# A change to a kernel

A Trainium2 kernel in raw Bass. Each change is traced through the code before it is run; then its result is given, and at the end why.

## The inputs

The reference program's inputs, by name, type and shape:

~~~text
x: float32 [4, 512, 128]
ctx_1024: float32 [4, 77, 128]
itok_BxS_0_255: int32 [4, 512]
mask_BxSxS2_if1: int32 [4, 512, 77]
mask_BxS2_bk0: bool [4, 77]
mask_SxS2_bk1: bool [512, 77]
L0_xattn_Wq: float32 [128, 128]
L0_xattn_bq: float32 [128]
L0_xattn_Wk: float32 [128, 128]
L0_xattn_bk: float32 [128]
L0_xattn_Wv: float32 [128, 128]
L0_xattn_bv: float32 [128]
L0_ffn_ln_g: float32 [128]
L0_ffn_ln_b: float32 [128]
L0_ffn_attn_w: float32 [128, 128]
L0_ffn_attn_b: float32 [128]
L0_ffn_gate_w: float32 [128, 8]
L0_ffn_w1: float32 [8, 128, 512]
L0_ffn_b1: float32 [8, 512]
L0_ffn_w2: float32 [8, 512, 128]
L0_ffn_b2: float32 [8, 128]
L0_ffn_next_w: float32 [128, 128]
L0_ffn_next_b: float32 [128]
L1_xattn_Wqkv: float32 [128, 384]
L1_xattn_bqkv: float32 [384]
L1_xattn_Wo: float32 [128, 128]
L1_xattn_bo: float32 [128]
L1_ffn_gate_w: float32 [8, 128]
L1_ffn_gate_proj_w: float32 [8, 256, 128]
L1_ffn_up_proj_w: float32 [8, 256, 128]
L1_ffn_down_proj_w: float32 [8, 128, 256]
L2_xattn_Wq: float32 [128, 128]
L2_xattn_bq: float32 [128]
L2_xattn_Wk: float32 [128, 128]
L2_xattn_bk: float32 [128]
L2_xattn_Wv: float32 [128, 128]
L2_xattn_bv: float32 [128]
L2_xattn_Wo: float32 [128, 128]
L2_xattn_bo: float32 [128]
L2_ffn_weight_q: int8 [128, 128]
L2_ffn_weight_scale: float32 [128]
L2_ffn_bias: float32 [128]
L3_xattn_Wqkv: float32 [4, 384, 128]
L3_xattn_bqkv: float32 [4, 384]
L3_xattn_Wo: float32 [4, 128, 128]
L3_xattn_bo: float32 [4, 128]
L3_xattn_Wq_c: float32 [4, 128, 128]
L3_xattn_Wkv_c: float32 [4, 256, 128]
L3_xattn_Wo_c: float32 [4, 128, 128]
L3_xattn_Wg: float32 [4, 512, 128]
L3_xattn_Wu: float32 [4, 512, 128]
L3_xattn_Wd: float32 [4, 128, 512]
L3_xattn_n1: float32 [4, 128]
L3_xattn_n2: float32 [4, 128]
L3_xattn_n3: float32 [4, 128]
L3_xattn_nf: float32 [128]
L3_ffn_router_w: float32 [128, 8]
L3_ffn_router_b: float32 [8]
L3_ffn_expert_w: float32 [8, 128, 128]
L3_ffn_expert_b: float32 [8, 128]
~~~

## The kernel

This version passes the check below. Parts that the changes do not touch are left out, as marked.

~~~python
import numpy as np
import concourse.bass as bass
from concourse import mybir
from contextlib import ExitStack
from itertools import zip_longest
P = 128
B, S, D = 4, 512, 128
NI = S // P
NT = B * NI
SC = 77
SK = SC + SC % 2
MASK_W = (SC + 3) // 4
G, HG, HR = 4, 4, 32
PART = 8
MROW, KROW, QROW = 24, 26, 27
MASKED = HR + SC
# ... lines 17 to 32 left out
for _n, _w in (("ident", P), ("causal", P), ("cumul", P), ("cos", NI * 8), ("sin", NI * 8),
# ... lines 34 to 38 left out
SLOT_HEAD = [8 * (s // 8) + 2 * (s % HG) + s // HG % 2 for s in range(16)]
# ... lines 40 to 48 left out
class Table:
# ... lines 50 to 61 left out
    def step(self, name, by, events):
        n = self.count[name] = self.count.get(name, 0) + by
        for ev in events:
            self.value.setdefault(ev, {})[name] = n
            if ev[0] == "free" and ev[1] in self.slots:
                ring, at = self.slots[ev[1]]
                if ev[1] in self.full[ring]:
                    self.full[ring].remove(ev[1])
                    self.idle[ring].append(at)
        return n
    def slot(self, ring, tile):
        if tile not in self.slots:
            if not self.idle[ring]:
                self.idle[ring].append(self.slots[self.full[ring].pop(0)][1])
            at = self.idle[ring].pop(0)
            self.earlier[tile] = self.holds.get((ring, at))
            self.holds[ring, at] = tile
            self.slots[tile] = ring, at
            self.full[ring].append(tile)
        return self.slots[tile][1]
# ... lines 82 to 88 left out
    def made(self, name, *events):
        name = f"{self.engine}_{name}"
        self.latest = (name, self.table.step(name, 1, events))
        return self.table.sem(name), 1
# ... lines 93 to 108 left out
    def then_inc(self, *a):
        return self
# ... lines 111 to 130 left out
UNITS = [
    dict(dh=8, stream="x", v=0, masked="l0", alibi=False, proj=False, bias_o=False, rms=False, first=True),
    dict(dh=4, stream="x", v=2, masked="l1", alibi=False, proj=True, bias_o=False, rms=False, first=True),
    dict(dh=4, stream="x", v=3, masked="l1", alibi=False, proj=True, bias_o=True, rms=False, first=False),
    dict(dh=8, stream="x", v=5, masked="", alibi=True, proj=True, bias_o=True, rms=False, first=True),
] + [
    dict(dh=8, stream="y", v=3 * l + 1, masked="l3", alibi=False, proj=True, bias_o=False, rms=True, first=True)
    for l in range(NL)
]
LOAD_AFTER = {0: 2, 1: 3, 2: 4, 3: 5, 4: 6, 5: 7}
MASK_AFTER = {"l0": None, "l1": 0, "l3": 3}
def context_steps(n, b):
    return [[("kv_project", n, b)], [("kv_cut", n, b)], [("kv_spread", n, b, 0)], [("kv_spread", n, b, 2)]]
AHEAD = 3
CLEARS = 9
def cross_steps(n):
    u = UNITS[n]
    def prepare(b):
        query = [[("q_project", n, b)], [("q_cut", n, b)]]
        if n == 3:
            s = [[], [], []] if b == 1 else []
            s += [[("f1_add", b)], [("stats", "u", n, b)], [("apply", "u", n, b)], [], [("turn", "u", n, b)]] + query
            got = [[("gather", b + 1, i)] for i in range(NI)] if b + 1 < B else []
            return beside(s, [[]] * (6 if b == 1 else 3) + (got[:2] + [[]] * 2 + got[2:] if b == 0 else got))
        if n >= 4 and b == 0:
            project, split, *spread = context_steps(n, b)
            return in_rows(*zip((0, 2, 4, 7), sum([project, split] + spread, [])), (1, ("turn", "u", n, b)),
                           (5, query[0][0]), (9, query[1][0]))
        s = [[("stats", "u", n, b)]] if u["first"] else []
        first = [[("apply", "u", n, b)], [], [], [("turn", "u", n, b)]] if u["first"] else []
# ... lines 161 to 196 left out
    def route(b):
        return [[("stats", "g1", 0, b)], [("apply", "g1", 0, b)], [], [("turn", "g1", 0, b)], [("gate", b)],
# ... lines 199 to 201 left out
    def quantised(b):
        quantise = [("quantise", b, k) for k in range(3)]
        if b > 1:
            return [[[]]] * b + [
                in_rows((3, ("stats", "f2", 0, b)), (5, ("apply", "f2", 0, b)), *zip((7, 9, 11), quantise)),
                in_rows((1, ("turn", "f2", 0, b)), (3, ("f2_matmul", b)), (6, ("stats", "in", 0, b)), (10, ("apply", "in", 0, b)))]
        head = [[("stats", "f2", 0, b)], [("apply", "f2", 0, b)] + quantise]
        tail = [[], [], [("turn", "f2", 0, b)], [("f2_matmul", b)], [("stats", "in", 0, b)], [("apply", "in", 0, b)]]
        if b:
            return [head, tail]
        tail += [[("stats", "s", 0, b), ("variance", "s", 0, b)], [("apply", "s", 0, b)], [], [("turn", "s", 0, b)],
                 [("qkv", 0, b, 0)], [("qkv", 0, b, 1), ("bias_o", 0)]]
        return [head, tail, [[("rotate", 0, b, k)] for k in range(6)] + [[("cut_q", 0, b)], [("cut_k", 0, b)]]]
    if n == 3:
        items = [[prepare(b), scores(b), attend(b)] for b in range(B)]
        items[1][1] = beside(items[1][1], [[("clear", k)] for k in range(CLEARS)])
        for b, item in enumerate(items):
# ... lines 219 to 221 left out
    after = (lambda b: [route(b), send(b)]) if n == 2 else (lambda b: [])
# ... lines 223 to 230 left out
def self_steps(l):
    def normalise(b):
        return in_rows((6, ("stats", "s", l, b)), (8, ("variance", "s", l, b)), (12, ("apply", "s", l, b)))
    def project_in(b):
        return in_rows((0, ("turn", "s", l, b)), (4, ("qkv", l, b, 0)), (8, ("qkv", l, b, 1)))
    def rotate(b, *rows):
        return in_rows(*[(row, ("rotate", l, b, k)) for k, row in rows])
    def prepare(b, g):
        if (l, b, g) == (0, 0, 0):
            return in_rows((11, ("qk_turn", l, b, g)))
        if (l, b) == (0, 0) and g < 3:
            return beside(in_rows((8, ("qk_turn", l, b, g))),
                          in_rows((0, ("stats", "s", l, 1)), (2, ("variance", "s", l, 1)), (4, ("apply", "s", l, 1)),
                                  (8, ("turn", "s", l, 1)), (10, ("qkv", l, 1, 0)), (12, ("qkv", l, 1, 1)))
                          if g == 1 else rotate(1, *[(k, 3 * k) for k in range(5)]))
        if b == 0 and l:
            return beside(in_rows((8, ("qk_turn", l, b, g))),
                          [in_rows((4, ("turn", "s", l, 1)), (10, ("qkv", l, 1, 0))),
# ... lines 249 to 278 left out
    begin = in_rows((0, ("stats", "s", l, 0)), (0, ("variance", "s", l, 0)), (2, ("apply", "s", l, 0)), (4, ("turn", "s", l, 0)),
# ... lines 280 to 283 left out
    return begin, [turned], items
def program_order():
    every = cross_steps(0) + [[[]]]
    every[1][0] = beside(every[1][0], [[], [], [], [("mask_turn", "l0")]])
    first = [[[[("stats", "f0", 0, b)], [("apply", "f0", 0, b), ("stats", "f0", 1, b)], [("apply", "f0", 1, b)], [], [],
               [("turn", "f0", 0, b)], [("turn", "f0", 1, b)], [("f0_attn", b)]],
# ... lines 290 to 302 left out
    for l in range(NL):
# ... lines 304 to 312 left out
        every += [[[[("stats", "f3", l, b)], [("apply", "f3", l, b)], [], [("turn", "f3", l, b)]],
                   [[("f3_hidden", l, b, c)] for c in range(4)],
                   [[("f3_down", l, b, i)] for i in range(NI)] + [[("f3_add", l, b)]]] for b in range(B)]
    every += [[[[("stats", "m0", 0, b)], [("apply", "m0", 0, b), ("m_add", b)]],
               [[("stats", "m1", 0, b)], [("apply", "m1", 0, b)], [("turn", "m1", 0, b)]],
# ... lines 318 to 346 left out
        return ("q_project", 4 + k, b)
    return ("f3_hidden", NL - 1, b, 3)
def build(nc, io):
    F32, BF, I32, FR = mybir.dt.float32, mybir.dt.bfloat16, mybir.dt.int32, mybir.dt.float32r
    U8, I8 = mybir.dt.uint8, mybir.dt.int8
    ALU, ACT, AX = mybir.AluOpType, mybir.ActivationFunctionType, mybir.AxisListType
    ORDER = program_order()
    with ExitStack() as ctx:
        T = Table(nc, ctx)
        def sb(name, shape, dt=F32):
            return ctx.enter_context(nc.sbuf_tensor(name, shape, dt))
# ... lines 358 to 370 stand in the diff
        unit_w = bufs("unit_w", 2, lambda n: sb(f"unit_w{n}", [P, U_W]))
        att_w = bufs("att_w", 1, lambda n: sb("att_w", [P, L_ATT]))[0]
        ffn_w = bufs("ffn_w", 1, lambda n: sb("ffn_w", [P, L_FFN]))[0]
        x = sb("x", [P, NT, D])
        hT = sb("hT", [P, B, S])
        hn = bufs("hn", 2, lambda n: sb(f"hn{n}", [P, NI, D]))
        kx = sb("kx", [P, HG, G, B * SK], FR)
        vx = sb("vx", [P, B, 8 * VPAIR])
        q_g = bufs("q_g", 4, lambda n: sb(f"q_g{n}", [P, 2, S], FR))
# ... lines 380 to 386 stand in the diff
        alive = sb("alive", [P, NT])
        bias_q = bias_q_raw[:, :].bitcast(BF).rearrange("p (t k) -> p t k", t=NT)
        k_extra = bias_q_raw[:, 0:G * SK].rearrange("p (g k) -> p g k", g=G)
        qkv = sb("qkv", [P, NI, 3 * D])
        blank = qkv[:, 0, D:2 * D]
# ... lines 392 to 397 stand in the diff
        rows = sb("rows", [P, ROW_W])
        mats = sb("mats", [P, MAT_W])
        ub = sb("ub", [P, 8, G])
        ubs = sb("ubs", [P, 8, G])
        ctxT = sb("ctxT", [P, B, SK])
        expert_b = sb("expert_b", [E8, D])
        wq8_words = sb("wq8", [P, D // 4], I32)
        wqb = sb("wqb", [P, D], BF)
        moments = bufs("moments", 3, lambda n: sb(f"moments{n}", [P, NI * 9]))
        rstd = bufs("rstd", 3, lambda n: sb(f"rstd{n}", [P, NI]))
        f2_hid = bufs("f2_hid", 2, lambda n: A[:, 5120 + S * n:5120 + S * n + S].rearrange("p (i d) -> p i d", i=NI))
        f2_scale = bufs("f2_scale", 2, lambda n: sb(f"f2_scale{n}", [P, 2 * NI]))
        f2_q = bufs("f2_q", 1, lambda n: bias_q_raw[:, G * SK:G * SK + S // 2].bitcast(BF))
        recip = sb("recip", [P, NI * 2 * HG])
# ... lines 412 to 415 left out
        maxima = [sb(f"maxima{n}", [P, NI, HG]) for n in range(2)]
# ... lines 417 to 420 left out
        slot = flat[:, 2 * NT:4 * NT].bitcast(I32).rearrange("p (k t) -> p k t", k=2)
        xT = bufs("xT", 3, lambda n: hT[:, :, :].rearrange("p b s -> p (b s)")[:, ES * n:ES * n + ES])
        ys = bufs("ys", 3, lambda n: A[:, 6144 + ES * n:6144 + ES * n + ES])
# ... lines 424 to 428 left out
        ident = const("ident")
# ... lines 430 to 435 left out
        mask_raw = hid[T.slot("hid", raw0)][:, :, :].rearrange("p c s -> p (c s)")[:, 0:NT * SC].bitcast(I32)\
            .rearrange("p (t k) -> p t k", t=NT)
        def raw_masks1():
            buf = hid[T.slot("hid", ("raw", "l1"))]
            words, octets = buf[:, 0, :].bitcast(I32), buf[:, 0, 0:(NI + B) * MASK_W].bitcast(U8)
            am_w = words[:, 0:NI * MASK_W].rearrange("p (i w) -> p i w", i=NI)
            pm_w = words[:, NI * MASK_W:(NI + B) * MASK_W].rearrange("p (b w) -> p b w", b=B)
            octets = octets.rearrange("p (n k) -> p n k", n=NI + B)
            either = buf[:, 1:4, :].rearrange("p c s -> p (c s)")[:, 0:NT * SC]
            return am_w, pm_w, octets[:, 0:NI, 0:SC], octets[:, NI:NI + B, 0:SC], either
        def raw_masks3():
            buf = hid[T.slot("hid", ("raw", "l3"))]
# ... lines 448 to 454 stand in the diff
        cand = wk[:, W8:2 * W8].rearrange("p (t e) -> p t e", e=E8)
        hot, ranks = (wk[:, 2 * W8 * n:2 * W8 * n + 2 * W8].rearrange("p (k t e) -> p k t e", k=2, e=E8) for n in (1, 2))
        hot_b = wk[:, 6 * W8:7 * W8].bitcast(BF).rearrange("p (k t e) -> p k t e", k=2, e=E8)
        base_b = wk[:, 7 * W8:7 * W8 + E8].bitcast(BF).rearrange("p (k e) -> p k e", k=2)
        tops, home, mine, goal, most = (wl[:, 2 * NI * n:2 * NI * n + 2 * NI].rearrange("p (k t) -> p k t", k=2)
                                        for n in range(5))
        seen = wl[:, 10 * NI:10 * NI + 2 * E8].rearrange("p (k e) -> p k e", k=2)
        def moe_views(b):
            k = prob[T.slot("prob", ("route", b))]
            W = NI * E8
            five = [k[:, W * n:W * n + W].rearrange("p (i e) -> p i e", e=E8) for n in range(5)]
            return *five, k[:, 5 * W:5 * W + NI], k[0:E8, S:2 * S]
        def f3_hidden_tiles(l, b):
            return [("hid", ("f3_hid", l, b))] if b < 2 else [("prob", ("f3_hid", l, b, k)) for k in range(2)]
        def f3_hidden_part(l, b, c):
            if b < 2:
                return hid[T.slot("hid", ("f3_hid", l, b))][:, c, :]
            return prob[T.slot("prob", ("f3_hid", l, b, c // 2))][:, S * (c % 2):S * (c % 2) + S]
        def expert_hidden(x8):
            buf = hid[T.slot("hid", ("f1_hid", x8))][:, :, :].rearrange("p c s -> p (c s)")
# ... lines 475 to 477 left out
        def head_at(g, i):
            h = SLOT_HEAD[HG * g + i]
# ... lines 480 to 483 left out
        def sync(e):
# ... lines 485 to 510 left out
            for dst, src in ((ctxT[:, :, :], io["ctxT"]), (ub[:, :, :], io["unit_b"])):
                e.dma_start(dst, src).then_inc(*landed("load_context", ("context",)))
# ... lines 513 to 517 left out
            for dst, src in ((vec[:, :], io["vecs"]), (mats[:, :], io["mats"]), (rows[:, :], io["rows"].partition_broadcast(P)),
                             (expert_b[:, :], io["expert_b"]), (wq8_words[:, :], io["wq8"])):
                e.dma_start(dst, src).then_inc(*landed("load_small", ("small",)))
# ... lines 521 to 543 left out
            def masks1():
                am_w, pm_w, *_ = raw_masks1()
                for w in need(T.freed("hid", ("raw", "l1"))):
# ... lines 547 to 555 left out
            def fetch(n, b, g, hp):
                tile, name = ("masked_q", n, b, g, hp), UNITS[n]["masked"]
                at = T.slot("masked_q", tile)
                to, sem, q = masked_q[at], f"fetch{at}", q_g[T.slot("q_g", ("q_g", n, b, g // 2))][:, g % 2, :]
                for w in need(T.freed("masked_q", tile), ("q_filled", n, b, g), ("mask_k", name)):
                    e.wait_ge(*w)
                if 2 * g + hp < AHEAD:
                    e.dma_start(to[HR:MASKED, :, :].bitcast(F32), mask_rows[name][:, b, :].unsqueeze(1).broadcast_to([SC, 2, S])).then_inc(
                        *landed(sem))
                for ii in range(2):
                    r = HR * (2 * hp + ii)
                    e.dma_start(to[0:HR, ii, :].bitcast(F32), q[r:r + HR, :].bitcast(F32)).then_inc(*landed(sem, *([tile] if ii else [])))
            def fetch_keys(n, b, half):
                tile = ("masked_k", n, b, half)
                at = T.slot("masked_k", tile)
                for w in need(T.freed("masked_k", tile), ("kv", n, b), ("masked_ones",)):
                    e.wait_ge(*w)
                for i in range(HG):
                    e.dma_start(masked_k[at][0:HR, :, i, :].bitcast(F32),
                                kx[HR * i:HR * i + HR, i, 2 * half:2 * half + 2, SK * b:SK * b + SK].bitcast(F32)).then_inc(
                        *landed(f"fetch_keys{at}", *([tile] if i == HG - 1 else [])))
# ... lines 577 to 592 left out
            def masks3(k):
                if k == 0:
                    seg_i, *_ = raw_masks3()
                    for w in need(T.freed("hid", ("raw", "l3"))):
# ... lines 597 to 617 left out
            for kind, *at in ORDER:
                if kind in do:
                    do[kind](*at)
# ... lines 621 to 625 left out
        def tensor(e):
            m = Marks(T, "pe")
            need, made = m.need, m.made
            def mm(out, lhsT, rhs, start=True, stop=True, turn=False):
                return e.matmul(out, lhsT, rhs, start=start, stop=stop, is_transpose=turn)
# ... lines 631 to 633 left out
            def mask_turn(name):
                for b in range(B):
# ... lines 636 to 641 left out
                    i_mm.then_inc(*made("turn", tile))
            def turn(kind, k, b):
                tile = ("turn", kind, k, b)
                s = wide[T.slot("wide", tile)]
                ring, held = norm_of(kind, k, b)[4]
                src = hn[T.slot(ring, held)]
# ... lines 648 to 650 left out
                for i in range(NI):
                    i_mm = mm(s[:, P * i:P * i + P], src[:, i, :], ident, turn=True)
                i_mm.then_inc(*made("turn", tile, *ends))
# ... lines 654 to 661 left out
                mm(s[0:SC, S:S + P], ctxT[:, b, 0:SC], wt[:, U_WV:U_WV + P]).then_inc(*made("project", tile))
            def q_project(n, b):
                tile = ("q_project", n, b)
                wt = unit_w[T.slot("unit_w", ("unit_w", n))]
                s = wide[T.slot("wide", tile)]
                for w in need(T.freed("wide", tile), ("turned", "u", n if UNITS[n]["first"] else n - 1, b)):
                    e.wait_ge(*w)
                for i in range(NI):
                    i_mm = mm(s[:, P * i:P * i + P], hT[:, b, P * i:P * i + P], wt[:, U_WQ:U_WQ + P])
                ends = [("free", ("unit_w", n))] if n == 0 and b == B - 1 else []
                i_mm.then_inc(*made("project", tile, *ends))
# ... lines 673 to 680 stand in the diff
                s = wide[T.slot("wide", tile)]
                for w in need(T.freed("wide", tile), ("q_high", n, b), ("q_twin", n, b)):
                    e.wait_ge(*w)
                turn_queries(s[:, 0:S], qt, 2 * pair)
                turn_queries(s[:, S:2 * S], qt, 2 * pair + 1).then_inc(*made("q_turn", tile))
            def q_full(n, b, g):
                tile = ("q_full", n, b, g)
                a = acc[T.slot("acc", tile)]
                for w in need(T.freed("acc", tile), ("max_in", n, b, g)):
                    e.wait_ge(*w)
                turn_queries(a, cut_queries(("qt", n, b)), g).then_inc(
                    *made("q_turn", tile, *([("free", ("qt", n, b))] if g == G - 1 else [])))
            def scores_max(n, b, g, half):
# ... lines 694 to 698 left out
                for tt in range(2):
                    t = 2 * half + tt
                    bank = s[:, S * tt:S * tt + HG * SK].rearrange("p (i k) -> p i k", i=HG)
                    if masked:
                        mm(bank, ident_b[:, :], bias_q[:, NI * b + t:NI * b + t + 1, :].broadcast_to([P, HG, SK]),
# ... lines 704 to 727 left out
            def values(n, b, g):
# ... lines 729 to 735 left out
                for i in range(HG):
                    p = prob[T.slot("prob", ("prob", n, b, g, i // 2))]
                    at0 = head_at(g, i)
                    i_mm = mm(a[HR * i:HR * i + HR, :], vx[0:SC, b, at0:at0 + HR], p[0:SC, S * (i % 2):S * (i % 2) + S],
# ... lines 740 to 742 left out
            def o_turn(kind, k, b, g):
                tile = ("o_turn", kind, k, b, g)
                s, src = wide[T.slot("wide", tile)], oT[T.slot("oT", ("oT", kind, k, b, g))]
                for w in need(T.freed("wide", tile), ("oT", kind, k, b, g)):
                    e.wait_ge(*w)
                for i in range(NI):
                    i_mm = mm(s[:, P * i:P * i + P], src[:, P * i:P * i + P], ident, turn=True)
                i_mm.then_inc(*made("o_turn", tile, ("free", ("oT", kind, k, b, g))))
            def out_turn(kind, k, b):
                tile = ("out_turn", kind, k, b)
                s, src = wide[T.slot("wide", tile)], o_tok[T.slot("o_tok", ("o_tok", kind, k, b))]
                for w in need(T.freed("wide", tile), ("o_norm", kind, k, b, G // 2 - 1)):
                    e.wait_ge(*w)
                for i in range(NI):
                    i_mm = mm(s[:, P * i:P * i + P], src[:, i, :], ident, turn=True)
                i_mm.then_inc(*made("out", tile, ("free", ("o_tok", kind, k, b))))
            def out_project(kind, k, b):
                tile, held = ("out_project", kind, k, b), ("oT", kind, k, b, "out")
                s, src = wide[T.slot("wide", tile)], oT[T.slot("oT", held)]
# ... lines 762 to 767 left out
                for i in range(NI):
                    i_mm = mm(s[:, P * i:P * i + P], src[:, P * i:P * i + P], wo)
# ... lines 770 to 785 left out
            def f0_down(b):
                tile, held = ("f0_down", b), ("f0_hid", b)
                s, h = wide[T.slot("wide", tile)], hid[T.slot("hid", held)]
# ... lines 789 to 824 left out
            def f1_turn(x8):
# ... lines 826 to 829 left out
                for c in range(EC):
                    i_mm = mm(s[:, P * c:P * c + P], prob[T.slot("prob", held)][:, P * c:P * c + P], ident, turn=True)
                i_mm.then_inc(*made("turn", tile, ("free", held)))
# ... lines 833 to 874 left out
            def qk_turn(l, b, g):
# ... lines 876 to 880 left out
                turn_queries(s[:, S:2 * S], k_tok, g).then_inc(*made("q_turn", tile))
            def causal_max(l, b, g, k):
# ... lines 883 to 888 left out
                for t in blocks:
                    for n, i in enumerate(heads_in):
                        r, at1 = slice(HR * i, HR * i + HR), S * n + at0
# ... lines 892 to 906 left out
            def self_logits(l, b, g, j, h0):
# ... lines 908 to 911 left out
                for jj in (j,) if j < 2 else (2, 3):
                    for i in (h0, h0 + 1):
                        r, at0 = slice(HR * i, HR * i + HR), S * (i - h0) + (S // 2 if jj == 3 else 0)
# ... lines 915 to 917 left out
            def self_values(l, b, g, j):
# ... lines 919 to 926 left out
                for i in range(HG):
# ... lines 928 to 935 left out
                    i_mm = mm(a[HR * i:HR * i + HR, P * j:S], vs[:, j, at0:at0 + HR], p, start=(g % 2, j) == (0, 0),
# ... lines 937 to 967 left out
            def m_turn(b):
# ... lines 969 to 973 left out
                for i in range(NI):
                    i_mm = mm(a[0:E8, P * i:P * i + P], cf[:, i, :], ident, turn=True)
# ... lines 976 to 996 left out
            do = dict(mask_turn=mask_turn, turn=turn, kv_project=kv_project, q_project=q_project, q_turn=q_turn,
                      q_full=q_full, max=scores_max, logits=logits, values=values, o_turn=o_turn, out_turn=out_turn,
                      out_project=out_project, f0_attn=f0_attn, f0_hidden=f0_hidden, f0_down=f0_down, f0_next=f0_next,
                      gate=gate, rank=rank, f1_turn=f1_turn, f1_hidden=f1_hidden, f1_down=f1_down, f2_matmul=f2_matmul,
                      qkv=qkv_project, bias_o=bias_o, qk_turn=qk_turn, causal_max=causal_max, self_full=self_full,
                      self_logits=self_logits, self_values=self_values, f3_hidden=f3_hidden, f3_down=f3_down,
                      m_route=m_route, m_turn=m_turn, m_bias=m_bias, m_experts=m_experts)
            for kind, *at in ORDER:
                if kind in do:
                    do[kind](*at)
                yield
        def vector(e):
            m = Marks(T, "dve")
# ... lines 1010 to 1015 stand in the diff
                for g in range(G):
                    e.tensor_copy(kx[:, i, g, :], small[:, 0:1].broadcast_to([P, B * SK])).then_inc(*made("begin"))
# ... lines 1018 to 1023 stand in the diff
            for w in need(("context",)):
                e.wait_ge(*w)
            for n in range(8):
                e.tensor_scalar(ubs[:, n, :], ub[:, n, :], const("kscale4" if n in (1, 2) else "kscale8"), None,
                                ALU.mult).then_inc(*made("begin", ("begun", "dve")))
            yield
            def find_alive(name):
                if name == "l0":
                    for w in need(own(), ("begun", "pool"), ("mask",)):
                        e.wait_ge(*w)
                    e.tensor_scalar(bias_q[:, :, 0:SC], mask_raw, 0.0, NEG, ALU.is_equal, ALU.mult).then_inc(
# ... lines 1035 to 1042 left out
            def stats(kind, k, b):
                stream, ready, _, _, _ = norm_of(kind, k, b)
                src = hn[T.slot("hn", ("hn", "f0", 0, b))] if stream == "h1" else tiles(streams[stream], b)
# ... lines 1046 to 1049 left out
                for i in range(NI):
                    e.bn_stats(st[:, i, :], src[:, i, :]).then_inc(*made("stats"))
# ... lines 1052 to 1074 left out
            def apply(kind, k, b):
# ... lines 1076 to 1078 left out
                src = hn[T.slot("hn", ("hn", "f0", 0, b))] if stream == "h1" else tiles(streams[stream], b)
# ... lines 1080 to 1091 left out
                for i in range(NI):
                    if rms:
                        i_op = e.tensor_scalar(dst[:, i, :], src[:, i, :], r[:, i:i + 1], None, ALU.mult)
                    else:
                        i_op = e.tensor_scalar(dst[:, i, :], src[:, i, :], mv[:, i, 0:1], r[:, i:i + 1], ALU.subtract,
# ... lines 1097 to 1100 left out
            def kv_project(n, b):
# ... lines 1102 to 1106 left out
                e.scalar_tensor_tensor(out=whole, in0=s[:, 0:G * SK].rearrange("p (g k) -> p g k", g=G),
                                       scalar=const("kscale4" if u["dh"] == 4 else "kscale8"),
                                       in1=ubs[:, n, :].unsqueeze(2).broadcast_to([P, G, SK]), op0=ALU.mult,
                                       op1=ALU.add).then_inc(*made("kv"))
                dh = u["dh"]
                pv = s[0:SC, S:S + 16 * dh].rearrange("p (c y r) -> p c y r", y=2, r=dh)
                bv = wt[0:SC, U_BV:U_BV + 16 * dh].rearrange("p (c y r) -> p c y r", y=2, r=dh)
                for w in need(own(), ("values", n - 1, b, G - 1) if n else None):
                    e.wait_ge(*w)
                e.tensor_tensor(heads_of(vx[0:SC, b, :])[:, :, :, 0:dh], pv, bv, ALU.add).then_inc(
                    *made("kv", ("free", ("kv_project", n, b))))
            def kv_cut(n, b):
                whole, high = (rope_b[:, S * k:S * k + G * SK].rearrange("p (g k) -> p g k", g=G) for k in range(2))
# ... lines 1120 to 1125 left out
                high_part(high, whole).then_inc(*made("kv"))
# ... lines 1127 to 1129 left out
            def kv_spread(n, b, i0):
                whole, high = (rope_b[:, S * k:S * k + G * SK].rearrange("p (g k) -> p g k", g=G) for k in range(2))
                for w in need(own()):
                    e.wait_ge(*w)
                for i in (i0, i0 + 1):
                    r = slice(HR * i, HR * i + HR)
                    e.scalar_tensor_tensor(out=kx[r, i, :, SK * b:SK * b + SK], in0=high[r],
                                           scalar=const("pick")[r, 1:2], in1=whole[r], op0=ALU.mult,
                                           op1=ALU.add).then_inc(*made("kv", *([("kv", n, b)] if i == HG - 1 else [])))
            def q_project(n, b):
                s, wt = wide[T.slot("wide", ("q_project", n, b))], unit_w[T.slot("unit_w", ("unit_w", n))]
                for w in need(own(), ("q_project", n, b)):
                    e.wait_ge(*w)
                ends = [("free", ("unit_w", n))] if b == B - 1 else []
                e.tensor_tensor(qkv[:, :, 0:D], by_tile(s[:, 0:S]),
                                wt[:, U_BQ:U_BQ + D].unsqueeze(1).broadcast_to([P, NI, D]), ALU.add).then_inc(
                    *made("q", ("q_added", n, b), ("free", ("q_project", n, b)), *ends))
            def q_cut(n, b):
                dh = UNITS[n]["dh"]
                qt = cut_queries(("qt", n, b))
                src = qkv[:, :, 0:D].rearrange("p t (h r) -> p t h r", r=dh)[:, :, 0:16, :]
# ... lines 1151 to 1157 stand in the diff
                    *made("q", ("q_high", n, b)))
            def fill_maxima(qt, g):
# ... lines 1160 to 1166 stand in the diff
            def scores_max(n, b, g, half):
                tile = ("max", n, b, g, half)
                s = wide[T.slot("wide", tile)]
                v = s[:, :].rearrange("p (t c) -> p t c", t=2)[:, :, 0:HG * SK]\
                    .rearrange("p t (i k) -> p t i k", i=HG)[:, :, :, 0:SC]
                for w in need(tile):
                    e.wait_ge(*w)
                e.tensor_reduce(maxima[g % 2][:, 2 * half:2 * half + 2, :], v, AX.X, ALU.max, negate=True).then_inc(
                    *made("max", ("free", tile)))
                if half == 1:
                    fill_maxima(cut_queries(("qt", n, b)), g).then_inc(*made("max_in", ("max_in", n, b, g)))
            def o_norm(kind, k, b, g):
                dh = UNITS[k]["dh"] if kind == "u" else 8
                tile, held = ("o_turn", kind, k, b, g), ("o_tok", kind, k, b)
                s, ot = wide[T.slot("wide", tile)], o_tok[T.slot("o_tok", held)]
                v = s[:, 0:S].rearrange("p (t i r) -> p t i r", t=NI, i=2 * HG)
# ... lines 1183 to 1186 left out
                out = ot[:, :, 2 * HG * g * dh:(2 * HG * g + 2 * HG) * dh].rearrange("p t (i r) -> p t i r", i=2 * HG)
                for w in need(own(), T.freed("o_tok", held)):
                    e.wait_ge(*w)
                e.tensor_tensor(out, v[:, :, :, 0:dh], rc.unsqueeze(3).broadcast_to([P, NI, 2 * HG, dh]),
# ... lines 1191 to 1203 left out
            def f0_attn(b):
                if b == 0:
                    for w in need(("small",)):
                        e.wait_ge(*w)
                    e.tensor_copy(wqb[:, :], wq8_words[:, :].bitcast(I8)).then_inc(*made("begin"))
# ... lines 1209 to 1315 left out
            def place(b):
                name, at = "place", slice(NI * b, NI * b + NI)
# ... lines 1318 to 1333 left out
                e.tensor_tensor(slot[:, :, at], goal, const("spare").rearrange("p (k t) -> p k t", k=2)[:, :, at],
                                ALU.add).then_inc(*made(name, ("placed", b)))
                e.scalar_tensor_tensor(out=share[:, :, at], in0=mine, scalar=float(CAP) + 0.5, in1=tops, op0=ALU.is_lt,
# ... lines 1337 to 1356 left out
            def f1_add(b):
# ... lines 1358 to 1360 left out
                for k in range(2):
                    for w in need(own()):
                        e.wait_ge(*w)
                    for i in range(NI):
                        t, at = NI * b + i, P * (NI * k + i)
                        e.scalar_tensor_tensor(out=x[:, t, :], in0=got[:, at:at + P], scalar=share[:, k, t:t + 1],
# ... lines 1367 to 1439 left out
                for w in need(own(), ("qkv", l, b, half), ("rotated", l, b - 1) if b else None):
                    e.wait_ge(*w)
                e.tensor_tensor(qkv[:, 2 * half:2 * half + 2, 0:2 * D], v[:, :, 0:2 * D], bias[:, :, 0:2 * D],
                                ALU.add).then_inc(*made("qkv", ("qkv_added", l, b, half)))
            def bias_o(l):
                row = att_w[:, L_BO:L_BO + P]
                for w in need(own(), ("bias_o", l)):
                    e.wait_ge(*w)
                e.tensor_tensor(row, wide[T.slot("wide", ("bias_o", l))][:, 0:P], row, ALU.add).then_inc(
                    *made("qkv", ("bias_added", l), ("free", ("bias_o", l))))
            def cut_q(l, b):
# ... lines 1451 to 1463 stand in the diff
                heads_in, blocks = CAUSAL_TILES[k]
                h, at0 = slice(heads_in[0], heads_in[-1] + 1), 0
                v = s[:, :].rearrange("p (i k) -> p i k", i=2)
                for w in need(tile):
                    e.wait_ge(*w)
                for t in blocks:
                    e.tensor_reduce(top[:, t, h], v[:, :, at0:at0 + P * t + P], AX.X, ALU.max, negate=True).then_inc(
                        *made("max", *([("free", tile)] if t == blocks[-1] else [])))
                    at0 += P * t + P
                if k == len(CAUSAL_TILES) - 1:
                    fill_maxima(cut_queries(("sqt", l, b)), g).then_inc(*made("max_in", ("smax_in", l, b, g)))
# ... lines 1475 to 1531 left out
            for kind, *at in ORDER:
                if kind in do:
                    do[kind](*at)
                yield
        def scalar(e):
# ... lines 1537 to 1541 left out
            def copy(out, src):
                return e.activation(out, src, ACT.Copy, bias=0.0, scale=1.0)
# ... lines 1544 to 1552 left out
            def turn(kind, k, b):
                tile, ends = ("turn", kind, k, b), []
# ... lines 1555 to 1627 left out
            def f0_hidden(b, i):
                tile, x8 = ("f0_hidden", b, i), (NI * b + i) % E8
                s, h = wide[T.slot("wide", tile)], hid[T.slot("hid", ("f0_hid", b))]
                for w in need(tile, T.freed("hid", ("f0_hid", b))):
# ... lines 1632 to 1653 left out
            def f1_hidden(x8, c, h):
                tile = ("f1_hidden", x8, c, h)
                half = expert_hidden(x8)[:, c, EH * h:EH * h + EH]
                for w in need(tile, T.freed("hid", ("f1_hid", x8))):
# ... lines 1658 to 1699 left out
            do = dict(mask_turn=mask_turn, turn=turn, apply=apply, qkv=qkv_project, q_turn=q_turn, q_full=q_full, logits=logits,
# ... lines 1701 to 1703 left out
            for kind, *at in ORDER:
                if kind in do:
                    do[kind](*at)
                yield
        def gpsimd(e):
            m = Marks(T, "pool")
            need, made, own, landed = m.need, m.made, m.own, m.landed
            e.memset(small[:, 0:1], 0.0).then_inc(*made("begin", ("blank",)))
            e.memset(blank, 0.0).then_inc(*made("begin", ("blank_rows",)))
            e.memset(vx[:, :, :], 0.0).then_inc(*made("begin"))
            for w in need(own()):
                e.wait_ge(*w)
            for b in range(B):
                e.memset(heads_of(vx[:, b, :])[:, :, :, VSUM], 1.0).then_inc(*made("begin"))
            for buf in o_tok:
                e.memset(buf[:, :, :], 0.0).then_inc(*made("begin"))
            e.memset(bias_q[:, :, :], 0.0).then_inc(*made("begin"))
            for i in range(2, HG):
                for g in range(G):
                    e.tensor_copy(kx[:, i, g, :], small[:, 0:1].broadcast_to([P, B * SK])).then_inc(
                        *made("begin", ("begun", "pool")))
# ... lines 1725 to 1736 left out
            def alive_(name):
                for held in masked_k:
                    e.tensor_copy(held[:, :, :, :].rearrange("p g i k -> p (g i) k"),
                                  const("ident")[:, HR:HR + SK].unsqueeze(1).broadcast_to([P, 2 * HG, SK])).then_inc(
                        *made("begin", ("masked_ones",)))
            def q_project(n, b):
                if not UNITS[n]["masked"]:
                    return
                dh = UNITS[n]["dh"]
                v = qkv[:, :, 0:16 * dh]
                for w in need(("q_added", n, b), ("alive", UNITS[n]["masked"])):
                    e.wait_ge(*w)
                e.tensor_tensor(v, v, alive[:, NI * b:NI * b + NI].unsqueeze(2).broadcast_to([P, NI, 16 * dh]),
                                ALU.mult).then_inc(*made("q", ("q_alive", n, b)))
            def q_cut(n, b):
# ... lines 1752 to 1765 stand in the diff
                if kind == "u" and not UNITS[k]["bias_o"]:
                    return
                if kind == "u":
                    stream, v = UNITS[k]["stream"], UNITS[k]["v"] + 1
                    bias = unit_w[T.slot("unit_w", ("unit_w", k))][:, U_BO:U_BO + P]
                else:
                    stream, v = "y", 3 * k + 1
                    bias = att_w[:, L_BO:L_BO + P]
                dst = tiles(streams[stream], b)
                ends = [("free", ("unit_w" if kind == "u" else "att_w", k))] if b == B - 1 else []
                for w in need(own(), ("added", kind, k, b), ("bias_added", k) if kind == "s" else None):
# ... lines 1777 to 1797 left out
                    e.indirect_dma_start(slots_in[:, :], bass.IndirectOffsetOnAxis(slot[:, k, t:t + 1], 0),
                                         hn[T.slot("hn", held)][:, i, :], None).then_inc(
                        *landed(f"scatter{b}", ("scattered", b), ("free", held)))
            def gather(b, i):
                held = ("got", b)
                for w in need(*[("stored_slots", x8) for x8 in range(E8)], T.freed("prob", held)):
                    e.wait_ge(*w)
                for k in range(2):
                    t, at = NI * b + i, P * (NI * k + i)
                    e.indirect_dma_start(prob[T.slot("prob", held)][:, at:at + P], None, slots_out[:, :],
                                         bass.IndirectOffsetOnAxis(slot[:, k, t:t + 1], 0)).then_inc(
                        *landed(f"gather{b}", held))
            def clear(k):
                for w in need(("f1_down", E8 - 1)):
                    e.wait_ge(*w)
                if k < CLEARS - 1:
                    e.memset(A[:, 640 * k:640 * k + 640], 0.0).then_inc(*made("clear"))
                    return
# ... lines 1816 to 1822 stand in the diff
            def f2_matmul(b):
                dst, held = tiles(x, b), ("f2_hid", b)
                for w in need(own(), ("f2_out", b)):
                    e.wait_ge(*w)
                e.tensor_tensor(dst, dst, f2_hid[T.slot("f2_hid", held)][:, :, :], ALU.add).then_inc(
                    *made("out", ("x", 7, b), ("free", held)))
            def masks3(k):
                if k == 0:
                    for w in need(own(), ("values", 3, B - 1, G - 1), ("kv", 3, B - 1)):
                        e.wait_ge(*w)
                    e.memset(bias_q[:, :, :], 0.0).then_inc(*made("mask", ("mask_cleared", "l3")))
            def rotate(l, b, k):
# ... lines 1835 to 1845 left out
                    t = slice(2 * k - 4, 2 * k - 2)
                    for w in need(own()):
                        e.wait_ge(*w)
                    e.tensor_tensor(qk[:, t], qk[:, t], cs[:, t].unsqueeze(2).broadcast_to([P, 2, 32, 8]),
                                    ALU.mult).then_inc(*made("rope"))
                else:
                    t = slice(2 * k - 8, 2 * k - 6)
                    for w in need(own()):
                        e.wait_ge(*w)
                    e.tensor_tensor(rot[:, t], rot[:, t], qk[:, t], ALU.add).then_inc(
                        *made("rope", *([("rotated", l, b)] if k == 5 else [])))
            def cut_q(l, b):
# ... lines 1858 to 1864 stand in the diff
                e.tensor_tensor(qt[:, :, :, 2 * PART:3 * PART], rot[:, :, 0:16, :], qt[:, :, :, 0:PART],
                                ALU.subtract).then_inc(*made("cut", ("sq_cut", l, b)))
            def cut_k(l, b):
                for w in need(own(), ("sk_top", l, b)):
                    e.wait_ge(*w)
                e.tensor_copy(k_tok[:, :, :, 2 * PART:3 * PART], k_tok[:, :, :, 0:PART]).then_inc(*made("cut"))
                e.tensor_tensor(k_tok[:, :, :, PART:2 * PART], rot[:, :, 16:32, :], k_tok[:, :, :, 0:PART],
                                ALU.subtract).then_inc(*made("cut", ("sk_cut", l, b)))
            def self_logits(l, b, g, j, h0):
                pb = ("sprob", l, b, g, j, h0)
                every, many = (self_tile(j)[1], 2) if j < 2 else (2 * P, 4)
# ... lines 1876 to 1889 left out
            do = dict(alive=alive_, q_project=q_project, stats=stats, variance=variance, rotate=rotate,
                      q_cut=q_cut, out_project=out_project, add_o=add_o, f0_next=f0_next, clear=clear,
# ... lines 1892 to 1894 left out
            for kind, *at in ORDER:
                if kind in do:
                    do[kind](*at)
# ... lines 1898 to 1923 left out
def heads(w, dh):
    out = np.zeros((w.shape[0], 16, HR), w.dtype)
    for part in range(3):
        out[:, :, PART * part:PART * part + dh] = w.reshape(w.shape[0], 16, dh)[:, SLOT_HEAD]
    return out.reshape(w.shape[0], 16 * HR)
def by_slot(w, dh):
    return w.reshape(w.shape[0], 16, dh)[:, SLOT_HEAD].reshape(w.shape)
def constants():
# ... lines 1932 to 1936 left out
    put("ident", np.eye(P))
# ... lines 1938 to 1945 left out
    row = r % HR
    put("kscale8", np.where(row < MROW, 8 ** -0.5, 1.0)[:, None])
    put("kscale4", np.where(row < MROW, 4 ** -0.5, 1.0)[:, None])
    low = row // PART == 1
# ... lines 1950 to 1958 left out
def position_rows():
    slopes = 2.0 ** (-8 + np.arange(16))
    k = np.zeros((HG, HR, G, SK), np.float32)
    for g in range(G):
        for i in range(HG):
            k[i, KROW, g] = -slopes[SLOT_HEAD[HG * g + i]] * np.arange(SK)
            k[i, QROW, g] = slopes[SLOT_HEAD[HG * g + i]]
# ... lines 1966 to 1970 left out
def layout(i):
# ... lines 1972 to 1974 left out
    def unit(n, dh, wq, wk, wv, bq, bk, bv, wo, bo):
        unit_w[n, :, U_WK:U_WK + 512] = heads(wk, dh)
        unit_w[n, :, U_WQ:U_WQ + wq.shape[1]] = by_slot(wq, dh)
# ... lines 1978 to 1980 left out
        kb = z((1, 16 * HR), f)
        if bq is not None:
            kb = heads(bk[None, :], dh)
            unit_rows[n, 0:bq.size] = by_slot(bq[None, :], dh)
            unit_rows[n, P:P + bv.size] = bv
        kb = kb.reshape(G, HG, HR)
        kb[:, :, MROW:MROW + 2] = 1.0
# ... lines 1988 to 2003 left out
    for l in range(NL):
        att_w[l, :, L_QKV:L_QKV + 384] = i["L3_xattn_Wqkv"][l].T
        for at in (L_QKV, L_QKV + P):
            att_w[l, :, at:at + P] = by_slot(att_w[l, :, at:at + P], 8)
# ... lines 2008 to 2012 left out
        for at in (0, P):
            att_rows[l, at:at + P] = by_slot(att_rows[None, l, at:at + P], 8)
        att_rows[l, 384:] = i["L3_xattn_bo"][l]
    vecs = z((P, VEC_W), f)
    for at, name in ((V_N1, "L3_xattn_n1"), (V_N2, "L3_xattn_n2"), (V_N3, "L3_xattn_n3")):
        vecs[:, at:at + NL] = i[name].T
    for at, name in ((V_LNG, "L0_ffn_ln_g"), (V_LNB, "L0_ffn_ln_b"), (V_ATTB, "L0_ffn_attn_b")):
        vecs[:, at] = i[name]
# ... lines 2021 to 2052 left out
~~~

## The check

Each version is built for the chip and then run in the instruction-level simulator with its race detector on. The run must end, and the outputs must be finite and agree with the reference within bounds. A version can fail by a data race, a semaphore race, a deadlock, NaN or inf, wrong values, a read of memory that it has not written, or a refusal by the build. The simulator fills memory that was never written with NaN and refuses most reads of bytes that still belong to an earlier tile.

## Change 1, to the kernel above

~~~diff
--- before.py
+++ after.py
@@ -358,13 +358,15 @@
         def bufs(ring, n, make):
             T.ring(ring, n)
             return [make(i) for i in range(n)]
+        a_at = -(-nc.sbuf_base // 32) * 32
         A = sb("A", [P, 8192])
         w1 = A[:, 0:4096].rearrange("p (e f) -> p e f", e=E8)
         w2 = A[:, 4096:8192].rearrange("p (e c d) -> p e c d", e=E8, c=4)
         gate1 = A[:, 0:2048].rearrange("p (e h) -> p e h", e=E8)
         up1 = A[:, 2048:4096].rearrange("p (e h) -> p e h", e=E8)
         down1 = A[:, 4096:6144].rearrange("p (e c d) -> p e c d", e=E8, c=2)
-        k_tok = A[:, 0:2048].rearrange("p (t h r) -> p t h r", t=NI, h=16)
+        k_tok = nc.alloc_sbuf_tensor_at("k_tok", [P, 2048], FR, offset=a_at)[:, :].rearrange(
+            "p (t h r) -> p t h r", t=NI, h=16)
         y = A[:, 6144:8192].rearrange("p (t d) -> p t d", t=NT)
         v_self = bufs("v_self", 3, lambda n: (A[:, 1536 * n + 2048:1536 * n + 3584] if n < 2 else sb("v_third", [P, 1536])[:, :])
                       .rearrange("p (t c) -> p t c", t=NI))
@@ -380,7 +382,9 @@
         prob = bufs("prob", 6, lambda n: sb(f"prob{n}", [P, 2 * S]))
         oT = bufs("oT", 2, lambda n: sb(f"oT{n}", [P, S]))
         o_tok = bufs("o_tok", 2, lambda n: sb(f"o_tok{n}", [P, NI, D]))
+        hid_at = [-(-nc.sbuf_base // 32) * 32 + 4 * NI * S * n for n in range(2)]
         hid = bufs("hid", 2, lambda n: sb(f"hid{n}", [P, 4, S]))
+        hid_parts = [nc.alloc_sbuf_tensor_at(f"hid_parts{n}", [P, NI, S], FR, offset=at) for n, at in enumerate(hid_at)]
         bias_q_raw = sb("bias_q", [P, NT * SK // 2])
         masked_q = bufs("masked_q", AHEAD, lambda n: sb(f"masked_q{n}", [P, 2, S], FR))
         masked_k = bufs("masked_k", 2, lambda n: sb(f"masked_k{n}", [P, 2, HG, SK], FR))
@@ -392,6 +396,7 @@
         rope_b = sb("rope_b", [P, NI * 2 * D])
         cst = sb("cst", [P, CONST_W])
         ident_b = sb("ident_b", [P, P], BF)
+        ident_r = sb("ident_r", [P, P], FR)
         causal_b = sb("causal_b", [P, P], BF)
         cumul_b = sb("cumul_b", [P, 2 * P], BF)
         vec = sb("vec", [P, VEC_W])
@@ -448,7 +453,7 @@
             late = buf[:, 0:3, :].rearrange("p c s -> p (c s)")[:, 0:NT * SC].rearrange("p (t k) -> p t k", t=NT)
             return buf[:, 3, 0:NT].bitcast(I32), buf[:, 3, NT:2 * NT], buf[:, 3, 2 * NT:3 * NT], late
         def cut_queries(key):
-            return hid[T.slot("hid", key)][:, :, :].rearrange("p t (h r) -> p t h r", h=16)
+            return hid_parts[T.slot("hid", key)][:, :, :].rearrange("p t (h r) -> p t h r", h=16)
         wk, wl = qkv[:, 0, D:3 * D], qkv[:, 1, D:3 * D]
         W8 = NI * E8
         probs = wk[:, 0:W8].rearrange("p (t e) -> p t e", e=E8)
@@ -673,8 +678,7 @@
             def turn_queries(out, qt, g):
                 h = HG * g
                 for i in range(NI):
-                    i_mm = mm(out[:, P * i:P * i + P], qt[:, i, h:h + HG, :].rearrange("p h r -> p (h r)"), ident,
-                              turn=True)
+                    i_mm = mm(out[:, P * i:P * i + P], qt[:, i, h:h + HG, :].rearrange("p h r -> p (h r)"), ident_r[:, :])
                 return i_mm
             def q_turn(n, b, pair):
                 tile, qt = ("q_turn", n, b, pair), cut_queries(("qt", n, b))
@@ -1010,6 +1014,8 @@
             need, made, own = m.need, m.made, m.own
             def high_part(out, src):
                 return e.tensor_scalar(out.bitcast(I32), src.bitcast(I32), HIGH, None, ALU.bitwise_and)
+            def top_part(out, src):
+                return e.tensor_copy(out, src)
             for w in need(("blank",)):
                 e.wait_ge(*w)
             for i in range(2):
@@ -1018,6 +1024,7 @@
             for w in need(("const",)):
                 e.wait_ge(*w)
             e.tensor_copy(ident_b[:, :], ident).then_inc(*made("begin"))
+            e.tensor_copy(ident_r[:, :], ident).then_inc(*made("begin"))
             e.tensor_copy(causal_b[:, :], const("causal")).then_inc(*made("begin"))
             e.tensor_copy(cumul_b[:, 0:P], const("cumul")).then_inc(*made("begin"))
             e.memset(cumul_b[:, P:2 * P], 1.0).then_inc(*made("begin"))
@@ -1151,7 +1158,7 @@
                 for w in need(own(), T.freed("hid", ("qt", n, b)), ("q_alive", n, b) if UNITS[n]["masked"] else None):
                     e.wait_ge(*w)
                 high = qt[:, :, :, 0:dh]
-                high_part(high, src).then_inc(*made("q", ("q_top", n, b)))
+                top_part(high, src).then_inc(*made("q", ("q_top", n, b)))
                 for w in need(own()):
                     e.wait_ge(*w)
                 e.tensor_tensor(qt[:, :, :, 2 * PART:2 * PART + dh], src, high, ALU.subtract).then_inc(
@@ -1160,7 +1167,7 @@
                 v, top = qt[:, :, HG * g:HG * g + HG, :], maxima[g % 2][:, :, :]
                 for w in need(own()):
                     e.wait_ge(*w)
-                high_part(v[:, :, :, MROW], top).then_inc(*made("max_in"))
+                top_part(v[:, :, :, MROW], top).then_inc(*made("max_in"))
                 for w in need(own()):
                     e.wait_ge(*w)
                 return e.tensor_tensor(v[:, :, :, MROW + 1], top, v[:, :, :, MROW], ALU.subtract)
@@ -1451,13 +1458,13 @@
                 qt, src = cut_queries(("sqt", l, b)), rot[:, :, 0:16, :]
                 for w in need(own(), T.freed("hid", ("sqt", l, b)), ("rotated", l, b)):
                     e.wait_ge(*w)
-                high_part(qt[:, :, :, 0:PART], src).then_inc(*made("cut", ("sq_top", l, b)))
+                top_part(qt[:, :, :, 0:PART], src).then_inc(*made("cut", ("sq_top", l, b)))
             def cut_k(l, b):
                 src = rot[:, :, 16:32, :]
                 before = ("sqk_turn", l, b - 1, G - 1) if b else ("sqk_turn", l - 1, B - 1, G - 1) if l else ("cleared",)
                 for w in need(own(), before):
                     e.wait_ge(*w)
-                high_part(k_tok[:, :, :, 0:PART], src).then_inc(*made("cut", ("sk_top", l, b)))
+                top_part(k_tok[:, :, :, 0:PART], src).then_inc(*made("cut", ("sk_top", l, b)))
             def causal_max(l, b, g, k):
                 tile, top = ("smax", l, b, g, k), maxima[g % 2]
                 s = wide[T.slot("wide", tile)]
@@ -1752,14 +1759,14 @@
                 dh, qt = UNITS[n]["dh"], cut_queries(("qt", n, b))
                 for w in need(own(), T.freed("hid", ("qt", n, b))):
                     e.wait_ge(*w)
-                e.memset(qt[:, :, :, MROW:HR], 0.0).then_inc(*made("q"))
+                e.memset(qt[:, :, :, MROW:HR].bitcast(F32), 0.0).then_inc(*made("q"))
                 for w in need(own(), ("q_top", n, b)):
                     e.wait_ge(*w)
                 e.tensor_copy(qt[:, :, :, PART:PART + dh], qt[:, :, :, 0:dh]).then_inc(*made("q", ("q_twin", n, b)))
                 if UNITS[n]["alibi"]:
                     for w in need(own()):
                         e.wait_ge(*w)
-                    e.memset(qt[:, :, :, KROW:KROW + 1], 1.0).then_inc(*made("q"))
+                    e.memset(qt[:, :, :, KROW:KROW + 1].bitcast(F32), 1.0).then_inc(*made("q"))
                     e.tensor_copy(qt[:, :, :, QROW], const("position").unsqueeze(2).broadcast_to([P, NI, 16])).then_inc(
                         *made("q", ("q_twin", n, b)))
             def out_project(kind, k, b):
@@ -1816,7 +1823,7 @@
                 e.memset(v_self[2], 0.0).then_inc(*made("clear"))
                 for w in need(own()):
                     e.wait_ge(*w)
-                e.memset(k_tok[:, :, :, MROW:MROW + 2], 1.0).then_inc(*made("clear"))
+                e.memset(k_tok[:, :, :, MROW:MROW + 2].bitcast(F32), 1.0).then_inc(*made("clear"))
                 for buf in v_self:
                     for t in range(NI):
                         e.memset(heads_of(buf[:, t, :])[:, :, :, VSUM], 1.0).then_inc(*made("clear", ("cleared",)))
@@ -1858,7 +1865,7 @@
                 qt = cut_queries(("sqt", l, b))
                 for w in need(own(), T.freed("hid", ("sqt", l, b))):
                     e.wait_ge(*w)
-                e.memset(qt[:, :, :, MROW:HR], 0.0).then_inc(*made("cut"))
+                e.memset(qt[:, :, :, MROW:HR].bitcast(F32), 0.0).then_inc(*made("cut"))
                 for w in need(own(), ("sq_top", l, b)):
                     e.wait_ge(*w)
                 e.tensor_copy(qt[:, :, :, PART:2 * PART], qt[:, :, :, 0:PART]).then_inc(*made("cut"))
~~~

### Trace

1. The hunks, in order.
- `a_at` is taken before `A`. `k_tok` becomes a separate FR tensor [P, 2048] at `a_at`.
- `hid_at` is taken before `hid`. `hid_parts` are two FR tensors [P, NI, S] at those offsets.
- `ident_r` [P, 128] FR is new.
- `cut_queries` returns views of `hid_parts`.
- `turn_queries` drops `turn=True` and multiplies by `ident_r`.
- `top_part` is a `tensor_copy`, and `ident_r` is filled in the vector prologue.
- `top_part` replaces `high_part` in vector `q_cut`, `fill_maxima`, `cut_q` and `cut_k`.
- The Pool memsets of `qt` and `k_tok` columns go through `.bitcast(F32)`.

2. Does `k_tok` still cover the first bytes of `A`? The base is rounded up to 32, then `A = sb("A", [P, 8192])` is the next allocation. `A` takes 32768 bytes per partition. `k_tok` takes 2048 * 4 = 8192 bytes, so it ends at word 2048, where `v_self[0]` begins (`1536 * 0 + 2048`). The old view had the same extent. If the allocator rounds to 32, both start at the same byte. Its rule is not printed, but the expression mirrors it deliberately.

3. The same for `hid`. Each buffer is 4 * 512 * 4 = 8192 bytes, and the offsets step by `4 * NI * S` = 8192. `hid_parts[0]` is therefore `hid0`, and `hid_parts[1]` is `hid1`. No `sb` call stands between `hid_at` and the two buffers. 8192 is a multiple of 32, so no padding arises between them. Slot numbers still come from `T.slot("hid", key)`, so `qt` for (n, b) lands in the bytes where it landed before.

4. Do the waits still cover these bytes under two names? Vector `q_cut` waits `T.freed("hid", ("qt", n, b))`, and Pool `q_cut` waits the same. `cut_q` waits `T.freed("hid", ("sqt", l, b))` on both engines. `q_full` with g == 3 marks `("free", ("qt", n, b))`. No wait is removed by the diff, and none depended on the tensor's name.

5. `k_tok` against `A`: do the clears come before its ones? `clear(k)` for k = 0..7 writes `A[:, 640*k : 640*k+640]`, words 0..5119. The last trip clears `v_self[2]`, waits `own()`, then writes `k_tok[..., MROW:MROW+2]` as 1.0. That wait is on the same engine's latest increment, so the clears of words 0..2047 have landed. `cut_k` for l = 0, b = 0 waits `("cleared",)`, which is marked after the ones. Columns 26..31 of each head keep the zeros from `clear`.

6. Is `ident_r` written before TensorE reads it? It is copied after the `("const",)` wait and increments the vector "begin" semaphore. The following `ubs` multiplications increment the same one, and the last of them carries `("begun", "dve")`. `find_alive("l0")` waits `own()`, which covers a later increment than that of `ident_r`. Vector `q_cut` waits `own()` again before its copy, and TensorE's `q_turn` waits `("q_high", n, b)`. The chain from copy to matmul is whole, as it is for `ident_b`. The copy's source is `ident`, loaded under `("const",)`.

7. The new matmul: is it still a transpose? `mm(out, lhsT, rhs)` gives `lhsT.T @ rhs`. With `lhsT = qt[:, i, h:h+4, :]`, [128 tokens, 128 columns], and `rhs` the identity, the result is [128 columns, 128 tokens], equal to the old one. For i = 0, 1, 3 it fills columns 0..127, 128..255 and 384..511. `s[:, 0:S]` is one 2 KiB bank and `s[:, S:2*S]` the next. Each call has `start=True`, which by the Trainium skill's page on PSUM clears bits over the bank but no data. Nothing accumulates later in these tiles, so the four pieces survive.

8. Operand dtypes: both operands are FR, with unit inner step, at 4-byte aligned addresses. The output is the fp32 bank. `q_turn`, `q_full` and `qk_turn` all pass FR views: `cut_queries(...)` or `k_tok`. No caller is left with an F32 source in the printed lines.

9. Is precision lost? Previously `high_part` masked bits and the remainder stayed F32 until `q_g`, which is already FR. Now `top_part` rounds to FR, and `src - high` measures the remainder against that rounded value. High plus remainder equals the source up to the rounding of a small remainder, which `q_g` would round anyway. In `fill_maxima`, MROW holds the rounded maximum and MROW+1 the difference. For keys, `cut_k` puts high, remainder, high beside the query's high, high, remainder. The pairing is unchanged. Multiplying an FR value by 1.0 and adding zeros keeps it.

10. A matmul adds over partitions, unlike the transpose. Can stale columns spread? For dh = 4, columns 4..7, 12..15 and 20..23 of a head are not written in `q_cut`. They keep earlier bytes of `hid`. A finite stale value times zero adds zero. A NaN would spread along its own output row only, since `lhsT` column m feeds output row m. The old transpose passed such a NaN into the same row as well, where the later product meets it. One NaN in that row already spoils that token, so the old version's finite outputs argue that the stale bytes are finite wherever scores use them.

11. The memsets: `e.memset(qt[:, :, :, MROW:HR].bitcast(F32), 0.0)` covers 8 columns per head in F32. The constants 0.0 and 1.0 are exact in FR. Would the builder object to F32 writers ahead of an FR matmul? The kernel zeroes `kx` by `tensor_copy` from `small`, which hints that memset and FR do not mix directly. It also fills FR `masked_q` through `to[0:HR, ii, :].bitcast(F32)`, and that feeds FR matmuls. An F32-viewed writer is therefore accepted at least for these DMAs. The Trainium skill does not say whether a memset is treated otherwise, so this stays the open risk.

12. Ordering within Pool `q_cut`: the memset, then `own()` and `("q_top", n, b)`, then the twin copy FR to FR. The vector writes columns 0.. and 16.., and Pool writes 8.. and 24..31; these are disjoint. `fill_maxima` writes columns 24 and 25 after the Pool memset. For n = 0, g = 0 its maximum comes from scores of queries turned after `("q_twin", n, b)`, so that order is kept.

13. Space: `ident_r` adds 512 bytes per partition, and the aliases are placed over existing bytes. The total cannot be formed from the printed lines.

14. Weighing: no race, semaphore or deadlock change appears, and values hold within rounding. The riskiest new access is the FR matmul over `hid_parts` and `k_tok`. Its ordering over `hid_parts` in `q_turn` closes with the `("q_high", n, b), ("q_twin", n, b)` wait. A build refusal over the F32 memsets or the placement is the main remaining way to fail. The forecast is a pass.

Verdict before the run: it passes the check (chance of passing: 69 in 100).

### Result

The version read memory that it had not written, or went out of bounds.

~~~text
RuntimeError: Attempt to read data for sbuf tensor hid_parts1_51 (id: 36) accessed memory that's potentially conflicting with
  - hid1 (line 357, 
~~~

## Trying a fix

The message, cut after "(line 357, ", says a read through `hid_parts1_51` (id 36) met bytes still belonging to `hid1`; line 357 is `sb`'s return. The line that sets it off is the new return of `cut_queries`. In units 1 and 2, `dh` is 4: `q_cut` writes columns 0..3, 8..11, 16..19 and 24..31 of each head's 32. Columns 4..7, 12..15 and 20..23 keep what `hid1` last received, likely a raw mask or `f0_hid`, yet `turn_queries` reads all 32. Step 10 weighed only their values. `k_tok` slips likewise: columns 26..31 hold zeros that `clear` wrote through `A`. A repair can write every read column through the new tensors. Pool is the place, since its wait for the freed slot and its `own()` already enclose such memsets.

~~~diff
--- before.py
+++ after.py
@@ -1761,4 +1761,6 @@
                     e.wait_ge(*w)
                 e.memset(qt[:, :, :, MROW:HR].bitcast(F32), 0.0).then_inc(*made("q"))
+                for c in (range(0, MROW, PART) if dh < PART else ()):
+                    e.memset(qt[:, :, :, c + dh:c + PART].bitcast(F32), 0.0).then_inc(*made("q"))
                 for w in need(own(), ("q_top", n, b)):
                     e.wait_ge(*w)
@@ -1825,4 +1827,5 @@
                     e.wait_ge(*w)
                 e.memset(k_tok[:, :, :, MROW:MROW + 2].bitcast(F32), 1.0).then_inc(*made("clear"))
+                e.memset(k_tok[:, :, :, MROW + 2:HR].bitcast(F32), 0.0).then_inc(*made("clear"))
                 for buf in v_self:
                     for t in range(NI):
~~~

All 32 columns of `qt` and `k_tok` are now written through the tensor that is read. The three memsets touch columns that no other engine writes, and the `own()` before the twin copy puts them under `q_twin`; the `k_tok` one stands before `cleared`. The table counts the extra increments, and no space is added. Remaining risks are an ownership rule coarser than bytes, left-out reads of `hid` or `A`, and rounding in the FR products. A pass is likelier than not. Chance of passing: 77 in 100.

The patched version passed the check.

The pass confirms that bytes written under `hid` were the fault; the patched version was not run on a chip. The first hunk removes the refused reads by writing the missing columns, at the price of three more Pool memsets for each `q_cut` with `dh=4`. As those columns meet zero key columns, the scores stay the same for finite leftovers, so the patch likely only quiets the check. Which tile left the bytes in `hid1` is not settled by the message. The `k_tok` hunk, not tested alone, writes zeros a second time; with it in place, `clear` could likely leave out words 0..2047 of `A`, since `cut_k` writes columns 0..23 and the two `k_tok` memsets write 24..31.

## Why change 1 failed

The rule that decides the case is the check's own: most reads of bytes that still belong to an earlier tile are refused, and a tensor laid over the same bytes under another name counts as another owner. The message bears that out.

In the kernel before the change, `cut_queries` viewed `hid` itself, and `k_tok` viewed `A`, so the checker saw one tensor on each side. The key side has zeros in the unwritten columns, because `heads(w, dh)` fills only `dh` columns of each part, so finite leftovers add nothing. By the code, then, likely only the checker objects; a chip run was not made.

The trace in hindsight. Step 10 found the very columns ("columns 4..7, 12..15 and 20..23 of a head are not written in `q_cut`") and asked only whether their values were finite. It never asked under which name they had last been written, though step 1 had listed the aliases as separate tensors and step 4 asked about "these bytes under two names".

Step 10's argument on NaN holds. The old transpose carried a NaN to one token of the row, and the identity product spreads it along that row's 128-token block, but one spoiled token would already have shown in the old outputs. Step 14 is wrong to call a build refusal the main remaining way to fail: the version was built and then refused in the simulator, and the patched version passes with the F32 memsets and the placement kept, which also settles the open risk of step 11.

Step 5 has the same gap: "Columns 26..31 of each head keep the zeros from `clear`". Those zeros go in through `A`, while `qk_turn` reads `k_tok`. That this would have been the next refusal is likely, but no run shows it, since both hunks were patched together.

To carry over. When a view is replaced by a separate tensor laid over the same bytes, list for each read every column and the name of its last writer. Narrow cases such as `dh=4`, and clears made through the old name, leave bytes of which this checker refuses most reads, even when their values are harmless.
